# Retuned attention slot schedule (max-row turns, look-ahead, order of loads and stores), coarser expert-weight ring loads, and shorter Pool subtractions in the weight split

A Trainium2 kernel in raw Bass, reviewed for correctness before it was run.

## The reference

~~~python
import numpy as np
import jax
import jax.numpy as jnp
def _softmax(x, axis=-1):
    return jax.nn.softmax(x, axis=axis)
def _gelu(x):
    return jax.nn.gelu(x, approximate=True)
def _silu(x):
    return jax.nn.silu(x)
def _sigmoid(x):
    return jax.nn.sigmoid(x)
def _layernorm(x, axis=-1, eps=1e-05):
    m = jnp.mean(x, axis=axis, keepdims=True)
    v = jnp.var(x, axis=axis, keepdims=True)
    return (x - m) / jnp.sqrt(v + eps)
def _scatter_add(tgt, idx, src, axis=0):
    return tgt.at[idx].add(src)
def _segment_sum(src, seg, n):
    return jax.ops.segment_sum(src, seg, n)
kernel_name = 'mk_adj_ffn_d2_adj_r2_f5fae4'
def setup_inputs(seed: int=0):
    np.random.seed(seed)
    _w = jnp.asarray
    def _rec_inputs():
        import jax
        import jax.numpy as jnp
        _gk = jax.random.key(seed)
        x = -0.0002928 + 1 * jax.random.normal(jax.random.fold_in(_gk, 1), (1354, 256), jnp.float32)
        _w = (1.0 + jnp.arange(1354, dtype=jnp.float32)) ** (-0.5)
        _w = _w / _w.mean()
        _pij = jnp.clip(0.0014771 * _w[:, None] * _w[None, :], 0.0, 1.0)
        _a = jax.random.uniform(jax.random.fold_in(_gk, 2), (1354, 1354)) < _pij
        _a = jnp.logical_or(_a, jnp.eye(1354, dtype=bool))
        _af = _a.astype(jnp.float32)
        _af = _af * jax.random.uniform(jax.random.fold_in(_gk, 3), (1354, 1354), jnp.float32, 0.05, 1)
        adj = _af
        return (x, adj)
    x, adj = _rec_inputs()
    def _L0_gnn_setup():
        import jax, jax.numpy as jnp
        import numpy as np
        N = 4096
        D = 256
        key = jax.random.key(seed)
        k1, k2 = jax.random.split(key)
        inp = jax.random.normal(k1, (N, D), dtype=jnp.float32)
        A = jax.random.uniform(k2, (N, N), dtype=jnp.float32)
        W = jnp.ones((D,), dtype=jnp.float32)
        return {'input': inp, 'A': A, 'W': W}
    _L0_gnn_all = _L0_gnn_setup()
    _L0_gnn_in = {k: v for k, v in _L0_gnn_all.items() if k in ('W',)}
    del _L0_gnn_all
    def _L0_ffn_setup():
        import jax, jax.numpy as jnp
        import numpy as np
        D_MODEL = 256
        D_FF = 1024
        N_HEADS = 8
        N_EXPERTS = 8
        TOP_K = 2
        CAPACITY_FACTOR = 1.6
        BATCH = 2048
        SEQ = 16
        LN_EPS = 1e-05
        def _layernorm(x, g, b):
            mu = x.mean(-1, keepdims=True)
            var = ((x - mu) ** 2).mean(-1, keepdims=True)
            return (x - mu) * jax.lax.rsqrt(var + LN_EPS) * g + b
        def _moe(xf, router_w, router_b, w1, b1, w2, b2):
            T = xf.shape[0]
            probs = jax.nn.softmax(xf @ router_w + router_b, axis=-1)
            _, topk_idx = jax.lax.top_k(probs, TOP_K)
            capacity = int(np.ceil(T * CAPACITY_FACTOR / N_EXPERTS))
            out = jnp.zeros_like(xf)
            tok = jnp.arange(T)
            for i in range(N_EXPERTS):
                mask = (topk_idx == i).any(-1)
                pos = jnp.where(mask, tok, T)
                sel = jnp.sort(pos)[:capacity]
                xi = xf[jnp.minimum(sel, T - 1)]
                hi = jax.nn.gelu(xi @ w1[i] + b1[i], approximate=False)
                yi = hi @ w2[i] + b2[i]
                out = out.at[sel].set(yi, mode='drop')
            return out
        key = jax.random.key(seed)
        ks = jax.random.split(key, 24)
        s = 0.02
        d, f, e = (D_MODEL, D_FF, N_EXPERTS)
        inp = {'x': jax.random.normal(ks[0], (BATCH, SEQ, d), dtype=jnp.float32), 'ln1_g': jnp.ones((d,), jnp.float32), 'ln1_b': jnp.zeros((d,), jnp.float32), 'ln2_g': jnp.ones((d,), jnp.float32), 'ln2_b': jnp.zeros((d,), jnp.float32), 'wq': jax.random.normal(ks[1], (d, d)) * s, 'bq': jnp.zeros((d,)), 'wk': jax.random.normal(ks[2], (d, d)) * s, 'bk': jnp.zeros((d,)), 'wv': jax.random.normal(ks[3], (d, d)) * s, 'bv': jnp.zeros((d,)), 'wo': jax.random.normal(ks[4], (d, d)) * s, 'bo': jnp.zeros((d,)), 'router_w': jax.random.normal(ks[5], (d, e)) * s, 'router_b': jnp.zeros((e,)), 'w1': jax.random.normal(ks[6], (e, d, f)) * s, 'b1': jnp.zeros((e, f)), 'w2': jax.random.normal(ks[7], (e, f, d)) * s, 'b2': jnp.zeros((e, d))}
        return inp
    _L0_ffn_all = _L0_ffn_setup()
    _L0_ffn_in = {k: v for k, v in _L0_ffn_all.items() if k in ('ln1_g', 'ln1_b', 'ln2_g', 'ln2_b', 'wq', 'bq', 'wk', 'bk', 'wv', 'bv', 'wo', 'bo', 'router_w', 'router_b', 'w1', 'b1', 'w2', 'b2')}
    del _L0_ffn_all
    def _L1_gnn_setup():
        import jax, jax.numpy as jnp
        import numpy as np
        N, IN_DIM, OUT_DIM = (4096, 256, 256)
        ALPHA = 0.2
        EPS = 1e-09
        key = jax.random.key(seed)
        k1, k2, k3, k4, k5 = jax.random.split(key, 5)
        feat = jax.random.normal(k1, (N, IN_DIM), dtype=jnp.float32)
        counting_attn = jax.random.uniform(k2, (N, N), dtype=jnp.float32)
        W = jax.random.normal(k3, (IN_DIM, OUT_DIM), dtype=jnp.float32) / np.sqrt(IN_DIM)
        attn_l = jax.random.normal(k4, (OUT_DIM, 1), dtype=jnp.float32) * 0.1
        attn_r = jax.random.normal(k5, (OUT_DIM, 1), dtype=jnp.float32) * 0.1
        return {'feat': feat, 'counting_attn': counting_attn, 'W': W, 'attn_l': attn_l, 'attn_r': attn_r}
    _L1_gnn_all = _L1_gnn_setup()
    _L1_gnn_in = {k: v for k, v in _L1_gnn_all.items() if k in ('W', 'attn_l', 'attn_r')}
    del _L1_gnn_all
    def _L1_ffn_setup():
        import jax, jax.numpy as jnp
        import numpy as np
        NUM_EXPERTS = 8
        TOP_K = 2
        HIDDEN = 256
        INTERMEDIATE = 1024
        BATCH, SEQ = (8, 1024)
        key = jax.random.key(seed)
        ks = jax.random.split(key, 7)
        s_in = 1.0 / np.sqrt(HIDDEN)
        s_mid = 1.0 / np.sqrt(INTERMEDIATE)
        return {'x': jax.random.normal(ks[0], (BATCH, SEQ, HIDDEN), jnp.float32), 'Wg': jax.random.normal(ks[1], (HIDDEN, NUM_EXPERTS), jnp.float32) * s_in, 'bg': jnp.zeros((NUM_EXPERTS,), jnp.float32), 'W1': jax.random.normal(ks[2], (NUM_EXPERTS, HIDDEN, INTERMEDIATE), jnp.float32) * s_in, 'b1': jnp.zeros((NUM_EXPERTS, INTERMEDIATE), jnp.float32), 'W2': jax.random.normal(ks[3], (NUM_EXPERTS, INTERMEDIATE, HIDDEN), jnp.float32) * s_mid, 'b2': jnp.zeros((NUM_EXPERTS, HIDDEN), jnp.float32)}
    _L1_ffn_all = _L1_ffn_setup()
    _L1_ffn_in = {k: v for k, v in _L1_ffn_all.items() if k in ('Wg', 'bg', 'W1', 'b1', 'W2', 'b2')}
    del _L1_ffn_all
    return {'x': x, 'adj': adj, 'L0_gnn_W': _L0_gnn_in['W'], 'L0_ffn_ln1_g': _L0_ffn_in['ln1_g'], 'L0_ffn_ln1_b': _L0_ffn_in['ln1_b'], 'L0_ffn_ln2_g': _L0_ffn_in['ln2_g'], 'L0_ffn_ln2_b': _L0_ffn_in['ln2_b'], 'L0_ffn_wq': _L0_ffn_in['wq'], 'L0_ffn_bq': _L0_ffn_in['bq'], 'L0_ffn_wk': _L0_ffn_in['wk'], 'L0_ffn_bk': _L0_ffn_in['bk'], 'L0_ffn_wv': _L0_ffn_in['wv'], 'L0_ffn_bv': _L0_ffn_in['bv'], 'L0_ffn_wo': _L0_ffn_in['wo'], 'L0_ffn_bo': _L0_ffn_in['bo'], 'L0_ffn_router_w': _L0_ffn_in['router_w'], 'L0_ffn_router_b': _L0_ffn_in['router_b'], 'L0_ffn_w1': _L0_ffn_in['w1'], 'L0_ffn_b1': _L0_ffn_in['b1'], 'L0_ffn_w2': _L0_ffn_in['w2'], 'L0_ffn_b2': _L0_ffn_in['b2'], 'L1_gnn_W': _L1_gnn_in['W'], 'L1_gnn_attn_l': _L1_gnn_in['attn_l'], 'L1_gnn_attn_r': _L1_gnn_in['attn_r'], 'L1_ffn_Wg': _L1_ffn_in['Wg'], 'L1_ffn_bg': _L1_ffn_in['bg'], 'L1_ffn_W1': _L1_ffn_in['W1'], 'L1_ffn_b1': _L1_ffn_in['b1'], 'L1_ffn_W2': _L1_ffn_in['W2'], 'L1_ffn_b2': _L1_ffn_in['b2']}
def reference(x, adj, L0_gnn_W, L0_ffn_ln1_g, L0_ffn_ln1_b, L0_ffn_ln2_g, L0_ffn_ln2_b, L0_ffn_wq, L0_ffn_bq, L0_ffn_wk, L0_ffn_bk, L0_ffn_wv, L0_ffn_bv, L0_ffn_wo, L0_ffn_bo, L0_ffn_router_w, L0_ffn_router_b, L0_ffn_w1, L0_ffn_b1, L0_ffn_w2, L0_ffn_b2, L1_gnn_W, L1_gnn_attn_l, L1_gnn_attn_r, L1_ffn_Wg, L1_ffn_bg, L1_ffn_W1, L1_ffn_b1, L1_ffn_W2, L1_ffn_b2):
    import jax
    import jax.numpy as jnp
    def _L0_gnn_ref(input, A, W):
        import jax, jax.numpy as jnp
        import numpy as np
        N = 4096
        D = 256
        hidden = input * W
        return A @ hidden
    def _L0_ffn_ref(x, ln1_g, ln1_b, ln2_g, ln2_b, wq, bq, wk, bk, wv, bv, wo, bo, router_w, router_b, w1, b1, w2, b2):
        import jax, jax.numpy as jnp
        import numpy as np
        D_MODEL = 256
        D_FF = 1024
        N_HEADS = 8
        N_EXPERTS = 8
        TOP_K = 2
        CAPACITY_FACTOR = 1.6
        BATCH = 2048
        SEQ = 16
        LN_EPS = 1e-05
        def _layernorm(x, g, b):
            mu = x.mean(-1, keepdims=True)
            var = ((x - mu) ** 2).mean(-1, keepdims=True)
            return (x - mu) * jax.lax.rsqrt(var + LN_EPS) * g + b
        def _moe(xf, router_w, router_b, w1, b1, w2, b2):
            T = xf.shape[0]
            probs = jax.nn.softmax(xf @ router_w + router_b, axis=-1)
            _, topk_idx = jax.lax.top_k(probs, TOP_K)
            capacity = int(np.ceil(T * CAPACITY_FACTOR / N_EXPERTS))
            out = jnp.zeros_like(xf)
            tok = jnp.arange(T)
            for i in range(N_EXPERTS):
                mask = (topk_idx == i).any(-1)
                pos = jnp.where(mask, tok, T)
                sel = jnp.sort(pos)[:capacity]
                xi = xf[jnp.minimum(sel, T - 1)]
                hi = jax.nn.gelu(xi @ w1[i] + b1[i], approximate=False)
                yi = hi @ w2[i] + b2[i]
                out = out.at[sel].set(yi, mode='drop')
            return out
        B, S, D = x.shape
        dk = D // N_HEADS
        h = _layernorm(x, ln1_g, ln1_b)
        q = (h @ wq + bq).reshape(B, S, N_HEADS, dk)
        k = (h @ wk + bk).reshape(B, S, N_HEADS, dk)
        v = (h @ wv + bv).reshape(B, S, N_HEADS, dk)
        scores = jnp.einsum('bqhd,bkhd->bhqk', q, k) / np.sqrt(dk).astype(np.float32)
        attn = jax.nn.softmax(scores, axis=-1)
        ctx = jnp.einsum('bhqk,bkhd->bqhd', attn, v).reshape(B, S, D)
        x = x + ctx @ wo + bo
        h2 = _layernorm(x, ln2_g, ln2_b)
        moe_out = _moe(h2.reshape(-1, D), router_w, router_b, w1, b1, w2, b2)
        return x + moe_out.reshape(B, S, D)
    def _L1_gnn_ref(feat, counting_attn, W, attn_l, attn_r):
        import jax, jax.numpy as jnp
        import numpy as np
        N, IN_DIM, OUT_DIM = (4096, 256, 256)
        ALPHA = 0.2
        EPS = 1e-09
        h = feat @ W
        a1 = h @ attn_l
        a2 = h @ attn_r
        a = jax.nn.leaky_relu(a1 + a2.T, ALPHA)
        a = a - jnp.max(a, axis=1, keepdims=True)
        nomi = jnp.exp(a) * counting_attn
        deno = jnp.sum(nomi, axis=1, keepdims=True)
        a_nor = nomi / (deno + EPS)
        ret = jax.nn.elu(a_nor @ h)
        return ret
    def _L1_ffn_ref(x, Wg, bg, W1, b1, W2, b2):
        import jax, jax.numpy as jnp
        import numpy as np
        NUM_EXPERTS = 8
        TOP_K = 2
        HIDDEN = 256
        INTERMEDIATE = 1024
        BATCH, SEQ = (8, 1024)
        B, S, H = x.shape
        xf = x.reshape(B * S, H)
        logits = xf @ Wg + bg
        probs = jax.nn.softmax(logits, axis=-1)
        _, top_idx = jax.lax.top_k(probs, TOP_K)
        mask = jnp.any(top_idx[:, :, None] == jnp.arange(NUM_EXPERTS)[None, None, :], axis=1)
        comb = probs * mask.astype(probs.dtype)
        out = jnp.zeros_like(xf)
        for e in range(NUM_EXPERTS):
            h = jax.nn.gelu(xf @ W1[e] + b1[e])
            y = h @ W2[e] + b2[e]
            out = out + comb[:, e:e + 1] * y
        return out.reshape(B, S, H)
    x = x + _L0_gnn_ref(_layernorm(x, axis=-1), adj, L0_gnn_W)
    x = x + _L0_ffn_ref(_layernorm(x, axis=-1)[None], L0_ffn_ln1_g, L0_ffn_ln1_b, L0_ffn_ln2_g, L0_ffn_ln2_b, L0_ffn_wq, L0_ffn_bq, L0_ffn_wk, L0_ffn_bk, L0_ffn_wv, L0_ffn_bv, L0_ffn_wo, L0_ffn_bo, L0_ffn_router_w, L0_ffn_router_b, L0_ffn_w1, L0_ffn_b1, L0_ffn_w2, L0_ffn_b2)[0]
    x = x + _L1_gnn_ref(_layernorm(x, axis=-1), adj, L1_gnn_W, L1_gnn_attn_l, L1_gnn_attn_r)
    x = x + _L1_ffn_ref(_layernorm(x, axis=-1)[None], L1_ffn_Wg, L1_ffn_bg, L1_ffn_W1, L1_ffn_b1, L1_ffn_W2, L1_ffn_b2)[0]
    return x
_drawn_inputs = setup_inputs
def setup_inputs(seed=0):
    import zlib
    import numpy as np
    out = dict(_drawn_inputs(seed))
    spreads = {'L0_gnn_W': (1.0, 0.2),
     'L0_ffn_ln1_g': (1.0, 0.6),
     'L0_ffn_ln1_b': (0.0, 0.77),
     'L0_ffn_ln2_g': (1.0, 0.2),
     'L0_ffn_ln2_b': (0.0, 0.287),
     'L0_ffn_bq': (0.0, 0.8),
     'L0_ffn_bk': (0.0, 2.0),
     'L0_ffn_bv': (0.0, 0.436),
     'L0_ffn_bo': (0.0, 0.283),
     'L0_ffn_router_b': (0.0, 0.1),
     'L0_ffn_b1': (0.0, 0.584),
     'L0_ffn_b2': (0.0, 0.366),
     'L1_ffn_bg': (0.0, 0.363),
     'L1_ffn_b1': (0.0, 0.748),
     'L1_ffn_b2': (0.0, 0.509)}
    factors = {'L0_ffn_wq': 8.0,
     'L0_ffn_wk': 8.0,
     'L0_ffn_wv': 7.384,
     'L0_ffn_wo': 2.88,
     'L1_gnn_attn_l': 3.589}
    for name, (base, spread) in spreads.items():
        noise = np.random.default_rng([zlib.crc32(name.encode()), seed]).standard_normal(out[name].shape)
        drawn = base * np.exp(spread * noise) if base else spread * noise
        out[name] = jnp.asarray(drawn.astype(out[name].dtype))
    for name, factor in factors.items():
        out[name] = (out[name] * factor).astype(out[name].dtype)
    return out
~~~

## The kernel before

This version passed the check below.

Parts that the change does not touch are left out, as marked.

~~~python
from contextlib import ExitStack
import numpy as np
import concourse.bass as bass
from concourse import mybir
F32 = mybir.dt.float32
F32R = mybir.dt.float32r
BF16 = mybir.dt.bfloat16
I32 = mybir.dt.int32
ALU = mybir.AluOpType
ACT = mybir.ActivationFunctionType
AX_X = mybir.AxisListType.X
P = 128
N = 1354
D = 256
DT = D // P
T = -(-N // P)
NP = T * P
LAST = N - (T - 1) * P
H = 8
DK = D // H
QC = 452
QB = 4
THIRDS = 3
COVER = THIRDS * QC
PARTS = (4, 4, 3)
NC4 = NP // QB
KB = 3
KC = 452
E = 8
F = 1024
FT = F // P
CAP = int(np.ceil(N * 1.6 / E))
CAPP = CAP + CAP % 2
CT = -(-CAPP // P)
CREM = CAPP - (CT - 1) * P
SLOTS0 = E * CAPP
TILES1 = (2 * N + E * (P - 1)) // P
SLOTS1 = TILES1 * P
ROW = D + 1 + E
AWAY = 4096.0
WCOLS = DT * F + FT * D + FT + DT
B1AT = DT * F + FT * D
B2AT = B1AT + FT
W1COLS = B2AT
RING = 4
SPLIT = 1024
PIECES = 8
SLOTCOLS = 2 * B1AT
LO1 = DT * F
AT2 = 2 * DT * F
FAR = 1.0e6
UNDER = -87.3365
EPS = 1e-5
SCALE = float(1.0 / np.sqrt(np.float32(DK)))
GA = 8
GB = T - GA
X_PARTS = ((0, 4), (4, 8), (8, T))
C_ID = 0
C_TRI = C_ID + P
C_VALID = C_TRI + P
C_LT = C_VALID + T
C_OFF = C_LT + E * E
C_LE = C_OFF + E
C_K = C_LE + E * E
C_TILE = C_K + T
C_TOK = C_TILE + TILES1 + 1
C_SPARE = C_TOK + T
C_END = C_SPARE + 1
V_G1, V_B1, V_G2, V_B2, V_BQ, V_BK = (2 * i for i in range(6))
V_RB, V_GB = 12, 13
V_END = 14
def shape_constants():
    c = np.zeros((P, C_END), np.float32)
    c[:, C_ID:C_ID + P] = np.eye(P)
    c[:, C_TRI:C_TRI + P] = np.triu(np.ones((P, P)), 1)
    tok = np.arange(T)[None, :] * P + np.arange(P)[:, None]
    c[:, C_VALID:C_VALID + T] = tok < N
    j, i = np.meshgrid(np.arange(E), np.arange(E), indexing="ij")
    c[:, C_LT:C_LT + E * E] = (j < i).reshape(1, -1)
    c[:, C_OFF:C_OFF + E] = np.arange(E) * CAPP + 1
    c[:, C_LE:C_LE + E * E] = (i <= j).reshape(1, -1)
    c[:, C_K:C_K + T] = np.arange(T) * P
    c[:, C_K] = -1
    c[:, C_TILE:C_TILE + TILES1 + 1] = np.arange(TILES1 + 1)
    c[:, C_TOK:C_TOK + T] = tok - AWAY
    c[:, C_SPARE] = NP + np.arange(P)
    return c
def build_program(nc, a, out):
    with ExitStack() as ctx:
# ... lines 90 to 93 left out
        def place(name, shape, dtype=F32, parts=P):
            offsets[name] = cursor[0]
            size = int(np.prod(shape)) * (2 if dtype == BF16 else 4)
            t = nc.alloc_sbuf_tensor_at(name, [parts] + list(shape), dtype, offset=cursor[0])
            cursor[0] += -(-size // 32) * 32
# ... lines 99 to 182 left out
        m_rows = place("m_rows", [P], F32R, 2 * T)
        part_hi = place("part_hi", [SPLIT], F32R)
        cursor[0] = offsets["lgt"]
        part = [place(f"part{i}", [SPLIT]) for i in range(2)]
        cursor[0] = offsets["lgt"]
        part_lo = [place(f"part_lo{i}", [SPLIT], F32R) for i in range(2)]
        assert cursor[0] <= offsets["mask"]
        cursor[0] = offsets["expo0"]
# ... lines 191 to 257 left out
        ps = ctx.enter_context(nc.psum_tensor("ps", [P, 8, 512], F32))
# ... lines 259 to 262 left out
        def scratch(name, shape):
            return nc.dram_tensor(name, shape, F32, kind="Internal").ap()
# ... lines 265 to 268 left out
        def sem(name):
            return ctx.enter_context(nc.semaphore(name))
# ... lines 271 to 347 left out
        WAL_DONE, MAX_TURNED, MAX_SPREAD, COMB_TURNED = 1, 2, 3, 4
# ... lines 349 to 368 left out
        s_part = [sem(f"weight_part_loaded{i}") for i in range(2)]
        s_part_split = sem("weight_part_split_step")
        s_hi_out = sem("weight_part_high_written")
        s_lo_out = [sem(f"weight_part_low_written{i}") for i in range(2)]
# ... lines 373 to 385 left out
        s_y1 = sem("y1_ready")
        s_y1a = sem("y1_first_half_scaled")
        s_share = sem("row_shares_multiplied")
        s_goal = sem("row_goals_ready")
        s_sum0 = sem("sums_begun")
        s_sum = sem("tile_added_to_sums")
        s_combt = sem("comb_t_ready")
        s_b2 = sem("b2_products_done")
        s_x2 = sem("layer0_tile_summed")
        s_out = sem("output_written")
        s_b2_add = sem("b2_added")
        qk_chunks = [(hi_d, lo_d, mt, c) for mt in range(DT) for hi_d, lo_d in ((q_hi_d, q_lo_d), (k_hi_d, k_lo_d))
                     for c in range(QB)]
        HALF = len(qk_chunks) // 2
        def qk_bank(n):
            return n if n < HALF else 3 + (n - HALF) % 5
        def qk_pieces(n):
            hi_d, lo_d, mt, c = qk_chunks[n]
            if hi_d is q_hi_d or c < QB - 1:
                return ((0, NC4, qk_bank(n)),)
            return ((0, N - c * NC4, qk_bank(n)), (N - c * NC4, NC4, qk_bank(n - c)))
        def qk_bias(n):
            hi_d, lo_d, mt, c = qk_chunks[n]
            v = (V_BQ if hi_d is q_hi_d else V_BK) + mt
            return vecs[:, v:v + 1]
        w_l0_b2 = [b[:, FT:FT + DT] for b in b_l0]
        W1 = slice(0, DT * F)
        W2 = slice(DT * F, B1AT)
        hg_flat = u_or_h[:, 0:T * D]
        UNITS = THIRDS * T
        CHUNKS = T * KB
        WTS = 16 * 8
        PARTS1 = E * B1AT // SPLIT
        PRIMED = 1
        primed = [s_exp, s_av, s_cr, *s_cout, s_h0, s_hlo, s_y0_ps, s_yt, s_yo_ps, s_yo, *s_ys,
                  s_g1, s_y1_ps, s_y1, s_ring]
        block = ctx.enter_context(nc.Block())
        GROUPS = [range(third * T + sum(PARTS[:n]), third * T + sum(PARTS[:n + 1]))
                  for third in range(H * THIRDS) for n in range(len(PARTS))]
        TURN = [(h + 1) * CHUNKS + h + min(2, (H - 1 - h) * CHUNKS) for h in range(H)]
        SLOTS = H * CHUNKS + H
        def chunk_of(slot):
            return divmod(slot - sum(at < slot for at in TURN), CHUNKS)
        FILL = TURN[0] + 7
        BESIDE = 4
        AHEAD = 8
        def slots_by(phase):
            return min(SLOTS, FILL + -(-SLOTS * (phase + 1) // len(GROUPS)) + min(phase + 1, AHEAD))
        YT_AT = 3
        @block.sync
        def _(sp):
            for n, (lo, hi) in enumerate(X_PARTS):
                sp.dma_start(x_res[:, lo:hi, :], a["x"][lo * P:hi * P, :].rearrange("(t p) d -> p t d", p=P)).then_inc(s_x[n], 16)
            sp.dma_start(const[:, :], a["const"]).then_inc(s_const, 16)
            sp.dma_start(rows[:, :, :].rearrange("p a d -> p (a d)"),
                         a["rows"].partition_broadcast(P)).then_inc(s_const, 16)
            adj = a["adj_t"].rearrange("(t p) n -> t p n", p=P)
            for j in range(3):
                sp.dma_start(adj0[j][:, :], adj[j]).then_inc(s_adj0[j], 16)
            for name, dst in (("vecs", vecs[:, :]), ("w_attn", w_attn[:, :, :, :]), ("w_graph", w_graph[:, :, 0:D]),
                              ("w_graph_t", w_graph_t[:, :, :]), ("attn_lr", attn_lr[:, :, :]),
                              ("w_router", w_router[:, :, :, :]), ("b2_l1", b2_l1[:, :])):
                sp.dma_start(dst, a[name]).then_inc(s_wts, 16)
            sp.dma_start(b1_l1[:, :, :], a["w_l1"][:, :, B1AT:W1COLS]).then_inc(s_wts, 16)
            def load_row(slots, loaded, readers, j, k):
                sp.wait_ge(readers, j - 2)
                sp.dma_start(slots[k][:, :], adj[j]).then_inc(loaded[k], 16)
            for j in range(3, T):
                load_row(adj0, s_adj0, s_alo, j, j % 3)
            sp.wait_ge(s_zero, 1)
            sp.dma_start(xs0_d.rearrange("(k p) d -> p k d", p=P),
                         zeros[:, None, 0:D].to_broadcast([P, SLOTS0 // P, D])).then_inc(s_zfill, 16)
            sp.dma_start(xs1_d.rearrange("(k p) d -> p k d", p=P),
                         zeros[:, None, :].to_broadcast([P, TILES1, ROW])).then_inc(s_zfill, 16)
            sp.dma_start(sum_d[NP:NP + P, :], zeros[:, 0:D]).then_inc(s_zfill, 16)
            sp.wait_ge(s_g0_row, T)
            for e in range(2):
                sp.dma_start(w_l0[e][:, :], a["w_l0"][e]).then_inc(s_w0[e], 16)
            def store_qk(n):
                hi_d, lo_d, mt, c = qk_chunks[n]
                there = (slice(mt * P, mt * P + P), slice(c * NC4, c * NC4 + NC4))
                sp.wait_ge(s_qk_hi, n + 1)
                sp.dma_start(hi_d[there], proj_hi[n % 3].bitcast(F32)[:, :]).then_inc(s_qk_out[n % 3], 16)
                sp.wait_ge(s_qk_lo, n + 1)
                sp.dma_start(lo_d[there], proj_lo[n % 3].bitcast(F32)[:, :]).then_inc(s_qk_out[n % 3], 16)
# ... lines 471 to 476 left out
            def load_stack(h):
                k, rows_at = h % 3, slice(h * DK, (h + 1) * DK)
                for b, src in enumerate((q_hi_d, q_hi_d, q_lo_d)):
                    sp.dma_start(q_st[k].bitcast(F32)[b * DK:(b + 1) * DK, :], src[rows_at, :]).then_inc(s_stack[k], 16)
                for b, src in enumerate((k_hi_d, k_lo_d, k_hi_d)):
                    sp.dma_start(k_st[k].bitcast(F32)[b * DK:(b + 1) * DK, :], src[rows_at, :]).then_inc(s_stack[k], 16)
            def load_values(k, h):
                sp.dma_start(v_st[k][:, :, 0:DK], v_all[:, :, h * DK:(h + 1) * DK]).then_inc(s_v_st[k], 16)
            def load_max(h):
                sp.wait_ge(s_mx, TURN[h] + 1)
                sp.dma_start(q_st[h % 3].bitcast(F32)[3 * DK:3 * DK + 2, :].rearrange("c (t p) -> c t p", p=P),
                             m_rows.bitcast(F32)[:, :]).then_inc(s_mload[h % 3], 16)
            load_stack(0)
            load_stack(1)
            sp.wait_ge(s_v, T)
            load_values(0, 0)
            load_values(1, 1)
            for n in range(HALF, 2 * HALF):
                store_qk(n)
            load_max(0)
            load_stack(2)
            def store_third(h, third):
                rows_at = slice((h % 4) * DK, (h % 4 + 1) * DK)
                cols = slice(third * QC, (third + 1) * QC)
                n = h * THIRDS + third
                if n == 0:
                    sp.wait_ge(s_pad, 1)
                sp.wait_ge(s_cr, PRIMED + n + 1)
                for b, dst in enumerate((ctx_even, den_even, ctx_odd, den_odd)):
                    sp.dma_start(dst[rows_at, h // 4, cols],
                                 ctx_raw[n % 2][b * DK:(b + 1) * DK, :]).then_inc(s_cout[n % 2], 16)
            for h in range(H):
                if h >= 1:
                    if h + 2 < H:
                        if h + 2 == H // 2:
                            stored(2 * HALF)
                        sp.wait_ge(s_s2, h * UNITS)
                        load_stack(h + 2)
                    store_third(h - 1, 2)
                    if h + 1 < H:
                        load_values((h + 1) % 2, h + 1)
                store_third(h, 0)
                store_third(h, 1)
                if h + 1 < H:
                    load_max(h + 1)
            store_third(H - 1, 2)
            def load_xs0(k, e):
                sp.dma_start(xs0[k][:, 0:CT - 1, :], xs0_d[bass.ds(e * CAPP, (CT - 1) * P), :]
                             .rearrange("(c p) d -> p c d", p=P)).then_inc(s_xs0[k], 16)
                sp.dma_start(xs0[k][0:CREM, CT - 1, :],
                             xs0_d[bass.ds(e * CAPP + (CT - 1) * P, CREM), :]).then_inc(s_xs0[k], 16)
            sp.wait_ge(s_scat, 16 * T)
            load_xs0(0, 0)
            load_xs0(1, 1)
            def experts(i, last):
                for k in range(2):
                    e = i * 2 + k
                    if not last:
                        sp.wait_ge(s_w1lo, e + 1)
                        sp.wait_ge(s_w2lo, e + 1)
                        sp.dma_start(w_l0[k][:, :], a["w_l0"][bass.ds(e + 2, 1), :, :]
                                     .rearrange("a p n -> p (a n)")).then_inc(s_w0[k], 16)
                        sp.wait_ge(s_xt_ps, e + 1)
                        load_xs0(k, e + 2)
                    sp.wait_ge(s_yo, PRIMED + e + 1)
                    sp.dma_start(ys0_d[bass.ds(e * CAPP, (CT - 1) * P), :].rearrange("(c p) d -> p c d", p=P),
                                 y0[k][:, 0:CT - 1, :]).then_inc(s_ys[k], 16)
                    sp.dma_start(ys0_d[bass.ds(e * CAPP + (CT - 1) * P, CREM), :],
                                 y0[k][0:CREM, CT - 1, :]).then_inc(s_ys[k], 16)
            with sp.Fori(0, E // 2 - 1) as i:
                experts(i, False)
            experts(E // 2 - 1, True)
            sp.wait_ge(s_y0_ps, PRIMED + E)
            for j in range(3):
                sp.dma_start(adj1[j][:, :], adj[j]).then_inc(s_adj1[j], 16)
            for t in range(T):
                sp.wait_ge(s_gath[t], 16)
            sp.wait_ge(s_hi_out, 16 * PARTS1)
            for k in range(2):
                sp.wait_ge(s_lo_out[k], 16 * (PARTS1 // 2))
            sp.dma_start(w_ring.bitcast(F32)[:, RING // 2:RING, :], w_split_d[:, RING // 2:RING, :]).then_inc(s_w1, 16)
            with sp.Fori(0, (T - 3) // 3) as i:
                for k in range(3):
                    load_row(adj1, s_adj1, s_w, i * 3 + (3 + k), k)
            for j in range(3 + (T - 3) // 3 * 3, T):
# ... lines 562 to 568 left out
            for e in range(RING, E):
                due = sp.value_load(ends_due[0:1, e - RING:e - RING + 1], min_val=PRIMED + 1, max_val=PRIMED + TILES1)
                sp.wait_ge(s_y1_ps, due)
                for c in range(PIECES):
                    cols = slice(c * SLOTCOLS // PIECES, (c + 1) * SLOTCOLS // PIECES)
                    sp.dma_start(w_ring.bitcast(F32)[:, e - RING, cols], w_split_d[:, e, cols]).then_inc(s_ring, 16)
                    sp.wait_ge(s_ring, PRIMED + 16 * ((e - RING) * PIECES + c + 1))
            sp.wait_ge(s_sum, 16 * TILES1)
            even = N // 64 * 64
# ... lines 578 to 582 left out
        def _(pool):
# ... lines 584 to 589 left out
                pool.memset(v_st[k][:, 0:T - 1, DK:2 * DK], 1.0).then_inc(s_vz, 1)
                pool.memset(v_st[k][:, T - 1, DK:2 * DK], 0.0).then_inc(s_vz, 1)
            pool.wait_ge(s_vz, 5)
            for k in range(2):
                pool.memset(v_st[k][0:LAST, T - 1, DK:2 * DK], 1.0).then_inc(s_vz, 1)
            for k in range(3):
                pool.memset(k_st[k].bitcast(F32)[3 * DK:3 * DK + 2, :], 1.0).then_inc(s_kone, 1)
            pool.wait_ge(s_vz, 7)
            pool.wait_ge(s_kone, 3)
            for n in range(HALF, 2 * HALF):
                pool.wait_ge(s_qk_hi, n + 1)
                pool.tensor_tensor(proj_lo[n % 3][:, :], proj[n % 3][:, :], proj_hi[n % 3].bitcast(F32)[:, :],
                                   ALU.subtract).then_inc(s_qk_lo, 1)
            pool.memset(ctx_even[:, :, COVER:NP], 0.0).then_inc(s_pad, 1)
            def load_part(n):
                e, c = divmod(n, B1AT // SPLIT)
                if n >= 2:
                    pool.wait_ge(s_lo_out[n % 2], 16 * (n // 2))
                pool.dma_start(part[n % 2][:, :], a["w_l1"][:, e, c * SPLIT:(c + 1) * SPLIT]).then_inc(s_part[n % 2], 16)
            def split_rows(n, low):
                e, c = divmod(n, B1AT // SPLIT)
                if c < DT * F // SPLIT:
                    return w_split_d[:, e, LO1 * low + c * SPLIT:LO1 * low + (c + 1) * SPLIT]
                at = AT2 + 2 * (c * SPLIT - DT * F)
                return w_split_d[:, e, at:at + 2 * SPLIT].rearrange("p (f b n) -> p f b n", b=2, n=D)[:, :, low, :]
            def shaped(n, tile):
                c = n % (B1AT // SPLIT)
                return tile[:, :] if c < DT * F // SPLIT else tile[:, :].rearrange("p (f n) -> p f n", n=D)
            load_part(0)
            for n in range(PARTS1):
                k = n % 2
                pool.wait_ge(s_part[k], 16 * (n // 2 + 1))
                if n:
                    pool.wait_ge(s_hi_out, 16 * n)
                pool.tensor_copy(part_hi[:, :], part[k][:, :]).then_inc(s_part_split, 1)
                pool.wait_ge(s_part_split, 2 * n + 1)
                pool.dma_start(split_rows(n, 0), shaped(n, part_hi.bitcast(F32))).then_inc(s_hi_out, 16)
                if n + 1 < PARTS1:
                    load_part(n + 1)
                pool.tensor_tensor(part_lo[k][:, :], part[k][:, :], part_hi.bitcast(F32)[:, :],
                                   ALU.subtract).then_inc(s_part_split, 1)
                pool.wait_ge(s_part_split, 2 * n + 2)
                pool.dma_start(split_rows(n, 1), shaped(n, part_lo[k].bitcast(F32))).then_inc(s_lo_out[k], 16)
            pool.wait_ge(s_hi_out, 16 * PARTS1)
            pool.wait_ge(s_zfill, 48)
            pool.wait_ge(s_norm_dve, normed_dve(3))
            pool.wait_ge(s_norm_act, normed_act(3))
            pool.wait_ge(s_idx, 1)
            for t in range(T):
                pool.indirect_dma_start(
                    out=xs0_d[:, :], out_offset=bass.IndirectOffsetOnAxis(ap=idx[:, 0, t:t + 1], axis=0),
                    in_=nat[:, t, :], in_offset=None, bounds_check=SLOTS0 - 1, oob_is_err=False).then_inc(s_scat, 16)
            pool.wait_ge(s_u2, T)
            pool.tensor_tensor(x_res[:, :, :], x_res[:, :, :], u[:, :, :], ALU.add).then_inc(s_x1u, 1)
            pool.wait_ge(s_scat, 16 * T)
            pool.memset(nat[:, :, :], 0.0).then_inc(s_gz, 1)
            pool.wait_ge(s_gz, 1)
            for k in range(2):
                pool.wait_ge(s_ys[k], PRIMED + 32 * (E // 2))
            for t in range(T):
                pool.indirect_dma_start(
                    out=nat[:, t, :], out_offset=None, in_=ys0_d[:, :],
                    in_offset=bass.IndirectOffsetOnAxis(ap=idx[:, 0, t:t + 1], axis=0),
                    bounds_check=SLOTS0 - 1, oob_is_err=False).then_inc(s_gath[t], 16)
            pool.wait_ge(s_norm_dve, normed_dve(5))
            pool.wait_ge(s_norm_act, normed_act(5))
            for n in range(2):
                pool.wait_ge(s_idx, 2 + n)
                for t in range(T):
                    pool.indirect_dma_start(
                        out=xs1_d[:, :], out_offset=bass.IndirectOffsetOnAxis(ap=idx[:, n, t:t + 1], axis=0),
                        in_=sent[:, t, :], in_offset=None, bounds_check=SLOTS1 - 1,
                        oob_is_err=False).then_inc(s_scat1, 16)
            def load_rows1(t):
                if t >= 3:
                    pool.wait_ge(s_x1_ps, t - 2)
                    pool.wait_ge(s_goal, t - 2)
                pool.dma_start(x1t[t % 3][:, :], xs1_d[t * P:(t + 1) * P, :]).then_inc(s_x1l[t % 3], 16)
            pool.wait_ge(s_scat1, 2 * 16 * T)
            for t in range(5):
# ... lines 670 to 682 left out
        def _(act):
# ... lines 684 to 686 left out
            def turned(r, g, b):
                for n in range(3):
                    lo, hi = 4 * n * P, min(4 * n + 4, T) * P
                    act.wait_ge(s_tr, 6 * r + 2 * n + 1)
                    if g is None:
                        act.activation(nt[:, 0, lo:hi], ps[:, 2 * n, 0:hi - lo], ACT.Identity).then_inc(s_tr_act, 1)
                    else:
                        act.activation(nt[:, 0, lo:hi], ps[:, 2 * n, 0:hi - lo], ACT.Identity,
                                       bias=vecs[:, b:b + 1], scale=vecs[:, g:g + 1]).then_inc(s_tr_act, 1)
# ... lines 696 to 712 left out
            def qk_high(n):
# ... lines 714 to 716 left out
                for lo, hi, bank in qk_pieces(n):
                    if n >= HALF:
                        act.activation(proj[n % 3][:, lo:hi], ps[:, bank, 0:hi - lo], ACT.Identity, bias=qk_bias(n))
                    last = act.activation(proj_hi[n % 3][:, lo:hi], ps[:, bank, 0:hi - lo], ACT.Identity, bias=qk_bias(n))
                last.then_inc(s_qk_hi, 1)
            for n in range(HALF):
                qk_high(n)
# ... lines 724 to 764 left out
            def expert0(i, k, first=False, more=True):
                e = i * 2 + k
                act.wait_ge(s_w1lo, e + 1)
                for f in range(FT):
# ... lines 769 to 772 left out
                    if f == YT_AT and not first:
                        rows_out(e - 1, 1 - k, i * 32 if k else i * 32 - 32)
                if more:
                    act.wait_ge(s_y0_ps, PRIMED + e)
                    weights_high(1 - k, i * 16 + (16 if k == 0 else 32))
                act.wait_ge(s_y0_ps, PRIMED + e + 1)
                act.wait_ge(s_yo_ps, PRIMED + e)
                for c in range(DT):
                    last = act.activation(y0_t[:, c, :], ps[:, 4 + c, 0:CAPP], ACT.Identity, bias=w_l0_b2[k][:, c:c + 1])
                last.then_inc(s_yt, 1)
            expert0(0, 0, first=True)
            expert0(0, 1)
# ... lines 785 to 800 left out
            for n in range(3):
                lo, hi = 4 * n * P, min(4 * n + 4, T) * P
                for c in range(2):
                    act.wait_ge(s_clip, 2 * n + c + 1)
# ... lines 805 to 817 left out
            for n in range(2):
                act.wait_ge(s_elu, n + 1)
                lo, hi = ((0, GA), (GA, T))[n]
                ef = hg_flat[:, lo * D:hi * D] if n else elu_exp[:, :]
                act.activation(ef, ef, ACT.Exp).then_inc(s_eexp, 1)
            root(6)
# ... lines 824 to 828 left out
            def gelu1(t, k, first=False):
# ... lines 830 to 833 left out
                for f in range(FT):
                    last = act.activation(h1[:, f, :], ps[:, 4 + f // 4, (f % 4) * P:(f % 4 + 1) * P],
                                          ACT.Gelu_apprx_tanh, bias=b1_l1[:, bass.ds(e, 1), f])
                last.then_inc(s_h1f, 1)
                act.wait_ge(s_h1f, t + 1)
                if not first:
# ... lines 840 to 848 left out
        def _(pe):
            def turn(r, k, src=nat):
                for n in range(3):
                    pe.wait_ge(s_norm_dve, normed_dve(k, min(4 * n + 3, T - 1)))
                    pe.wait_ge(s_norm_act, normed_act(k, min(4 * n + 3, T - 1)))
                    for c in range(DT):
                        for t in range(4 * n, min(4 * n + 4, T)):
                            last = pe.transpose(ps[:, 2 * n + c, (t - 4 * n) * P:(t - 4 * n + 1) * P],
                                                src[:, t, c * P:(c + 1) * P], ident)
                        last.then_inc(s_tr, 1)
            def turned(r):
                pe.wait_ge(s_tr_act, 3 * r + 3)
# ... lines 861 to 880 left out
            def qk_product(n):
                hi_d, lo_d, mt, c = qk_chunks[n]
                w = w_attn[:, 0 if hi_d is q_hi_d else 1, :, :]
                if n >= HALF + 5:
                    pe.wait_ge(s_qk_hi, n - 4)
# ... lines 886 to 891 left out
            for t in range(T):
                if t < 8:
                    pe.wait_ge(s_qk_lo, 4 * (t // 4) + 4)
                else:
                    pe.wait_ge(s_v, t - 7)
                for kt in range(DT):
# ... lines 898 to 900 left out
            def fill_slot(i):
                if i >= 3:
                    pe.wait_ge(s_mx, i - 2)
                if i in TURN:
                    pe.wait_ge(s_hl, TURN.index(i) + 1)
                    pe.transpose(ps[0:2 * T, i % 3, 0:P], m_hl.bitcast(F32)[:, :], ident).then_inc(s_s1, 1)
                else:
                    h, n = chunk_of(i)
                    if n == 0:
# ... lines 910 to 928 left out
            def group_values(group):
# ... lines 930 to 935 left out
                for g in group:
                    if g % T == T - 1:
                        values(g, 0, 0, QC // 2)
                        values(g, 1, QC // 2, QC).then_inc(s_av, 1)
                    else:
                        values(g, g % T % 2, 0, QC).then_inc(s_av, 1)
            pe.wait_ge(s_v, T)
# ... lines 943 to 953 left out
            for j, group in enumerate(GROUPS):
                slots = list(range(slots_by(j - 1) if j else FILL, slots_by(j)))
                for g in GROUPS[j + 1] if j + 1 < len(GROUPS) else ():
                    if slots:
                        fill_slot(slots.pop(0))
# ... lines 959 to 962 left out
            for t in range(T):
                pe.wait_ge(s_ctx, 2 + min((t * P + P - 1) // QC, THIRDS - 1))
                if t >= 8:
                    pe.wait_ge(s_u2, t - 7)
# ... lines 967 to 994 left out
            def xs_in(k, e, need):
                pe.wait_ge(s_xs0[k], need)
                pe.wait_ge(s_xt, e)
                for c in range(DT):
                    for s in range(CT):
                        w = P if s < CT - 1 else CREM
                        mm = pe.transpose(ps[:, c, s * P:s * P + w], xs0[k][0:w, s, c * P:(c + 1) * P],
                                          const[0:w, C_ID:C_ID + w])
                mm.then_inc(s_xt_ps, 1)
            def exact(out, k, at, hi, lo, first, last):
                w_cols = slice(at, at + P)
                pe.matmul(out, w_hi[k][:, w_cols], hi, start=first, stop=False)
                pe.matmul(out, w_hi[k][:, w_cols], lo, start=False, stop=False)
                return pe.matmul(out, w_lo[k][:, w_cols], hi, start=False, stop=last)
            def rows_out(e):
                pe.wait_ge(s_yt, PRIMED + e + 1)
                pe.wait_ge(s_yo, PRIMED + e)
                for s in range(CT):
                    w = P if s < CT - 1 else CREM
                    for c in range(DT):
                        mm = pe.transpose(ps[0:w, 6 + s // 2, (s % 2) * D + c * P:(s % 2) * D + (c + 1) * P],
                                          y0_t[:, c, s * P:s * P + w], ident)
                mm.then_inc(s_yo_ps, 1)
            def expert0(i, k, first=False, more=True):
# ... lines 1019 to 1029 left out
                if more:
                    xs_in(1 - k, e + 1, i * 32 + (32 if k == 0 else 64))
                pe.wait_ge(s_w2lo, e + 1)
                for c in range(DT):
# ... lines 1034 to 1063 left out
            def spread(n):
                lo, hi = 4 * n * P, min(4 * n + 4, T) * P
                for kt in range(DT):
                    mm = pe.matmul(ps[:, 3 + n, 0:hi - lo], left_wide[:, kt, :], nt[:, kt, lo:hi],
# ... lines 1068 to 1175 left out
        def _(dve):
# ... lines 1177 to 1197 left out
            def normed(src, dst, masked=False):
# ... lines 1199 to 1201 left out
                for t in range(0, T, 2):
                    last = apply(t, src, dst)
                    if masked and t == T - 1:
                        step(last)
                        last = dve.tensor_scalar(dst[:, t, :], dst[:, t, :], valid[:, t:t + 1], None, ALU.mult)
                    last.then_inc(s_norm_dve, 1)
            def turned(r, g, b):
                for n in range(3):
# ... lines 1210 to 1224 left out
            for t in range(T):
# ... lines 1226 to 1228 left out
                step(dve.tensor_copy(hid_hi[:, t, :], nat[:, t, :]))
                dve.tensor_tensor(hid_lo[:, t, :], nat[:, t, :], hid_hi.bitcast(F32)[:, t, :], ALU.subtract).then_inc(s_hid, 1)
                dve.wait_ge(s_ahi, t + 1)
                dve.tensor_tensor(adj_lo[t % 2][:, :], adj0[t % 3][:, :], adj_hi[t % 2].bitcast(F32)[:, :],
                                  ALU.subtract).then_inc(s_alo, 1)
            dve.tensor_copy(tri_b[:, :], const[:, C_TRI:C_TRI + P])
            dve.wait_ge(s_ones, 1)
# ... lines 1236 to 1257 left out
            def qk_low(n):
                dve.wait_ge(s_qk_hi, n + 1)
                for lo, hi, bank in qk_pieces(n):
                    last = dve.scalar_tensor_tensor(out=proj_lo[n % 3][:, lo:hi], in0=ps[:, bank, 0:hi - lo], scalar=qk_bias(n),
                                                    in1=proj_hi[n % 3].bitcast(F32)[:, lo:hi], op0=ALU.add, op1=ALU.subtract)
                last.then_inc(s_qk_lo, 1)
            for n in range(HALF):
                qk_low(n)
# ... lines 1266 to 1282 left out
            def neg_max(h, i):
# ... lines 1284 to 1288 left out
                dve.scalar_tensor_tensor(out=m_hl[:, T:2 * T], in0=negm[:, :], scalar=-1.0, in1=m_hl.bitcast(F32)[:, 0:T],
                                         op0=ALU.mult, op1=ALU.subtract).then_inc(s_hl, 1)
            def normalize(c, cols, placed):
                for n in placed:
# ... lines 1293 to 1363 left out
            def xs_t(e):
                dve.wait_ge(s_xt_ps, e + 1)
                for c in range(DT):
                    last = dve.tensor_scalar(xs_t_all[:, c, :], ps[:, c, 0:CAPP], vecs[:, V_G2 + c:V_G2 + c + 1],
                                             vecs[:, V_B2 + c:V_B2 + c + 1], ALU.mult, ALU.add)
                last.then_inc(s_xs_f, 1)
                dve.wait_ge(s_xs_f, e + 1)
                dve.tensor_copy(xs_hi[:, :, :], xs_t_all[:, :, :]).then_inc(s_xs_hi, 1)
                dve.wait_ge(s_xs_hi, e + 1)
                dve.tensor_tensor(xs_lo[:, :, :], xs_t_all[:, :, :], xs_hi.bitcast(F32)[:, :, :],
                                  ALU.subtract).then_inc(s_xt, 1)
            def first_low(e, k):
                dve.wait_ge(s_whi, e * 2 + 1)
                dve.tensor_copy(b_l0[k][:, :], w_l0[k][:, B1AT:WCOLS])
                dve.tensor_tensor(w_lo[k][:, W1], w_l0[k][:, W1], w_hi[k].bitcast(F32)[:, W1],
                                  ALU.subtract).then_inc(s_w1lo, 1)
            def second_low(e, k):
                dve.wait_ge(s_whi, e * 2 + 2)
                dve.tensor_tensor(w_lo[k][:, W2], w_l0[k][:, W2], w_hi[k].bitcast(F32)[:, W2],
                                  ALU.subtract).then_inc(s_w2lo, 1)
            def expert0(i, k, more=True):
                e = i * 2 + k
                for f in range(FT):
# ... lines 1387 to 1391 left out
                    dve.tensor_tensor(h_lo[:, f, :], h0[f % 2][:, :], h_hi.bitcast(F32)[:, f, :],
                                      ALU.subtract).then_inc(s_hlo, 1)
                if more:
                    xs_t(e + 1)
# ... lines 1396 to 1429 left out
            step(dve.tensor_copy(a_all[:, :], ps[:, 6, 0:1]))
            dve.tensor_scalar(agap[:, :], a12[:, :, 1], a_all[:, :], None, ALU.subtract).then_inc(s_am, 1)
            for n in range(3):
                lo, hi = 4 * n * P, min(4 * n + 4, T) * P
                dve.wait_ge(s_a1, n + 1)
                for c in range(2):
                    dve.tensor_scalar(pq_rows[:, c, lo:hi], ps[:, 3 + n, 0:hi - lo], a_all[:, :], 0.0,
                                      ALU.add, (ALU.min, ALU.max)[c]).then_inc(s_clip, 1)
            dve.wait_ge(s_pq, 6)
            def weigh(j, k, loaded):
# ... lines 1440 to 1460 left out
            def elu(n, lo, hi):
# ... lines 1462 to 1464 left out
                xf = x_res[:, lo:hi, :].rearrange("p t d -> p (t d)")
                dve.tensor_scalar(ef, zf, 0.0, None, ALU.min).then_inc(s_elu, 1)
                dve.wait_ge(s_eexp, n + 1)
                step(dve.scalar_tensor_tensor(out=zf, in0=zf, scalar=0.0, in1=ef, op0=ALU.max, op1=ALU.add))
# ... lines 1469 to 1524 left out
            step(dve.tensor_scalar(loads, texp[:, :], 1.0 - RING, 0.0, ALU.add, ALU.max))
            dve.tensor_scalar(tile_need[:, :], loads, 16.0 * PIECES, float(PRIMED), ALU.mult, ALU.add).then_inc(s_te, 1)
            dve.wait_ge(s_small, COMB_TURNED)
            for n in range(3):
                lo, hi = 4 * n * P, min(4 * n + 4, T) * P
                last = dve.tensor_copy(comb_t[:, lo:hi], ps[0:E, n, 0:hi - lo])
            last.then_inc(s_combt, 1)
            for t in range(T):
                dve.wait_ge(s_b2, t + 1)
# ... lines 1534 to 1543 left out
            def x1_split(t):
# ... lines 1545 to 1548 left out
                dve.wait_ge(s_x1hi, t + 1)
                dve.tensor_tensor(x1_lo[:, :, :], turned_x, x1_hi.bitcast(F32)[:, :, :], ALU.subtract).then_inc(s_x1t, 1)
            def h1_low(t, k):
                dve.wait_ge(s_h1, t + 1)
                dve.tensor_tensor(h1_lo[k][:, :, :], h1[:, :, :], h1_hi[k].bitcast(F32)[:, :, :],
                                  ALU.subtract).then_inc(s_h1lo, 1)
            def h1_copy(t):
                dve.wait_ge(s_h1_ps, t + 1)
# ... lines 1557 to 1605 left out
def kernel(**inputs):
# ... lines 1607 to 1635 left out
    aps = {k: nc.dram_tensor(k, v.shape, mybir.dt.from_np(v.dtype), kind="ExternalInput").ap() for k, v in arrays.items()}
    out = nc.dram_tensor("out", (N, D), F32, kind="ExternalOutput").ap()
# ... lines 1638 to 1640 left out
~~~

## The change

The change shortens stalls in the attention phase. It lets score-maximum chunks run further ahead, moves the transpose of each later head's maxima (the last head's apart) two chunks later, and issues the load of those maxima before the middle third of the previous head is stored. The layer-1 ring reloads use three larger DMAs per expert instead of eight. The Pool subtraction that forms the low weight parts is issued as two half-width instructions, so each one holds the SBUF port shared with VectorE for less time.

~~~diff
--- before.py
+++ after.py
@@ -43,9 +43,9 @@
 B2AT = B1AT + FT
 W1COLS = B2AT
 RING = 4
 SPLIT = 1024
-PIECES = 8
+PIECES = 3
 SLOTCOLS = 2 * B1AT
 LO1 = DT * F
 AT2 = 2 * DT * F
 FAR = 1.0e6
@@ -421,15 +421,15 @@
                   s_g1, s_y1_ps, s_y1, s_ring]
         block = ctx.enter_context(nc.Block())
         GROUPS = [range(third * T + sum(PARTS[:n]), third * T + sum(PARTS[:n + 1]))
                   for third in range(H * THIRDS) for n in range(len(PARTS))]
-        TURN = [(h + 1) * CHUNKS + h + min(2, (H - 1 - h) * CHUNKS) for h in range(H)]
+        TURN = [(h + 1) * CHUNKS + h + min(4 if h else 2, (H - 1 - h) * CHUNKS) for h in range(H)]
         SLOTS = H * CHUNKS + H
         def chunk_of(slot):
             return divmod(slot - sum(at < slot for at in TURN), CHUNKS)
         FILL = TURN[0] + 7
         BESIDE = 4
-        AHEAD = 8
+        AHEAD = 14
         def slots_by(phase):
             return min(SLOTS, FILL + -(-SLOTS * (phase + 1) // len(GROUPS)) + min(phase + 1, AHEAD))
         YT_AT = 3
         @block.sync
@@ -515,11 +515,11 @@
                     store_third(h - 1, 2)
                     if h + 1 < H:
                         load_values((h + 1) % 2, h + 1)
                 store_third(h, 0)
-                store_third(h, 1)
                 if h + 1 < H:
                     load_max(h + 1)
+                store_third(h, 1)
             store_third(H - 1, 2)
             def load_xs0(k, e):
                 sp.dma_start(xs0[k][:, 0:CT - 1, :], xs0_d[bass.ds(e * CAPP, (CT - 1) * P), :]
                              .rearrange("(c p) d -> p c d", p=P)).then_inc(s_xs0[k], 16)
@@ -625,10 +625,12 @@
                 pool.wait_ge(s_part_split, 2 * n + 1)
                 pool.dma_start(split_rows(n, 0), shaped(n, part_hi.bitcast(F32))).then_inc(s_hi_out, 16)
                 if n + 1 < PARTS1:
                     load_part(n + 1)
-                pool.tensor_tensor(part_lo[k][:, :], part[k][:, :], part_hi.bitcast(F32)[:, :],
-                                   ALU.subtract).then_inc(s_part_split, 1)
+                for half in (slice(0, SPLIT // 2), slice(SPLIT // 2, SPLIT)):
+                    last = pool.tensor_tensor(part_lo[k][:, half], part[k][:, half], part_hi.bitcast(F32)[:, half],
+                                              ALU.subtract)
+                last.then_inc(s_part_split, 1)
                 pool.wait_ge(s_part_split, 2 * n + 2)
                 pool.dma_start(split_rows(n, 1), shaped(n, part_lo[k].bitcast(F32))).then_inc(s_lo_out[k], 16)
             pool.wait_ge(s_hi_out, 16 * PARTS1)
             pool.wait_ge(s_zfill, 48)
~~~

## The check

The check is the build for the chip, then a run in the instruction-level simulator with its race detector on. The run must end, and the outputs must be finite and agree with the reference within bounds. The ways it can end:

A. it passes
B. a data race: two accesses to the same memory (SBUF, PSUM or DRAM) that nothing orders, a PSUM bank conflict among them
C. a semaphore race: a wait that different increments can meet, or an increment or clear that is not ordered with a wait and can change what the wait sees
D. deadlock or hang: instructions wait on each other for ever, whether the build finds the cycle, the simulator stops, or the run times out
E. NaN or inf turns up in an output or on the way
F. wrong values: finite, but they differ from the reference by more than the check allows
G. a read of memory that was never written or still holds another tile's data, or an access out of bounds
H. the build refuses the kernel: no space, an operand or instruction that the hardware rules do not allow, or a check of the builder such as low-precision accumulation
I. the chip stops the program with an error

## The review, before the run

**Ring pieces.** `SLOTCOLS` is 8192. The bounds `c * SLOTCOLS // PIECES` are 0, 2730, 5461 and 8192, so the uneven slices cover every column once. SP waits for `PRIMED + 16 * ((e - RING) * PIECES + c + 1)`, which is 1+16 up to 1+192. The consumer's need is `loads * 16 * PIECES + PRIMED`, from the same constant. The first reloaded expert needs 49 and the last needs 193. Slot reuse is still guarded by `sp.wait_ge(s_y1_ps, due)`. All offsets are multiples of 4 bytes. Safe.

**Turn slots.** `CHUNKS` is 33 and `SLOTS` is 272. `TURN` becomes 35, 71, 105, ..., 241, 271: all distinct, with the last one on the final slot. `chunk_of(67)` gives (2, 0) and `chunk_of(72)` gives (2, 4), so no chunk is lost or repeated. `TURN[0]` and `FILL` (42) do not move, so the prologue is unchanged. Banks remain `i % 3`, guarded by `pe.wait_ge(s_mx, i - 2)`.

**Look-ahead against loaded stacks.** Head h+2's first chunk is slot 34h+67.
- For h≥2, `slots_by` reaches it in phase 9h+2. For h=1 it is phase 12, and for h=0 phase 5.
- `load_stack(h + 2)` waits only for `s_s2 >= h * UNITS`, which PE completes in phase 9h-2. Everything before it in SP's order is also available by then.
- Phases with more slots than units already existed with `AHEAD = 8`: phase 1 had five slots against three units. Leftover slots must therefore already be handled.

**Swap of `load_max(h + 1)` and `store_third(h, 1)`.** This is the main deadlock suspicion.
- Slot `TURN[h + 1]` = 34h+71 is filled in phase 6 for h=0 (`slots_by(5)` = 71, so it is the first slot there). It is filled in phase 13 for h=1 (`slots_by(12)` = 105) and in phase 9h+3 for h≥2.
- Until the load passes, third 3h+1 is not stored, so its `ctx_raw` buffer is held. The next user of that parity is third 3h+3, which finishes only in phase 9h+11.
- Third 3h+2 uses the other parity, and `store_third(h, 0)` is still issued before the load. No cycle appears.
- The write to `q_st[(h+1) % 3]` rows 96:98 must follow head h-2's second scores. SP's `s_s2` wait in iteration h-1 covers that without the `s_cr` wait that now comes later.
- `m_rows` is a single buffer. The PE slot for `TURN[h+1]` follows the first of head h's second scores, which needs the maxima of head h loaded. The order survives even if the hidden DVE code relied on it.

The DVE slot loop and the uses of `BESIDE` are not shown. The first phase of a third supplies four or five slots until they run out at 272 in phase 56. `BESIDE = 4` itself does not change.

**Pool halves.** `part_lo[k]` lies on the same bytes as `part[k]`, so the subtraction is in place. The halves are disjoint, and neither reads what the other writes. There is still one increment per pair, so `2 * n + 1` and `2 * n + 2` stay exact over `PARTS1` = 32 trips.

The first half has no increment of its own, yet the store reads both halves after waiting for the second. The Trainium skill's GPSIMD Engine Reference says each core starts the next instruction after finishing its share of the previous one, and that completion needs all eight cores. The second completion therefore implies the first. The passing kernel already relies on in-order completion on other engines: on ScalarE, `proj` is written without an increment before the signalled `proj_hi`.

The place that deserves the least trust is this unsignalled Pool write. The shown Pool code otherwise signals every compute instruction, so it gives no precedent for the detector's view of Pool.

**Numerics.** The same values are computed in the same precision. No new uninitialised read appears.

Chances: A 72%, B 12%, C 2%, D 8%, E 0.5%, F 2%, G 1%, H 2%, I 0.5%.

Forecast: A

## The result

The version passed the check. It also gave the right result on a Trainium2 chip.

## An earlier try

An earlier version of this change failed with a semaphore race:

~~~text
SemaphoreRace: SP (I-690) waits for semaphore $223 w_ring_reloaded >= 17, which can be met by SP (I-687) (incremented it to 17) and also by SP (I-688) (incremented it to 33): on hardware the wait may pass after either.
~~~

From that version to this one:

~~~diff
--- before.py
+++ after.py
@@ -38,19 +38,19 @@
 SLOTS1 = TILES1 * P
 ROW = D + 1 + E
 AWAY = 4096.0
 WCOLS = DT * F + FT * D + FT + DT
 B1AT = DT * F + FT * D
 B2AT = B1AT + FT
 W1COLS = B2AT
 RING = 4
 SPLIT = 1024
-PIECES = 8
+PIECES = 3
 SLOTCOLS = 2 * B1AT
 LO1 = DT * F
 AT2 = 2 * DT * F
 FAR = 1.0e6
 UNDER = -87.3365
 EPS = 1e-5
 SCALE = float(1.0 / np.sqrt(np.float32(DK)))
 GA = 8
 GB = T - GA
@@ -566,21 +566,19 @@
             sp.dma_start(sum_d[0:NP, :].rearrange("(t p) d -> p t d", p=P), x_res[:, :, :]).then_inc(s_sum0, 16)
             sp.wait_ge(s_te, 1)
             sp.wait_ge(s_w1, 32)
             for e in range(RING, E):
                 due = sp.value_load(ends_due[0:1, e - RING:e - RING + 1], min_val=PRIMED + 1, max_val=PRIMED + TILES1)
                 sp.wait_ge(s_y1_ps, due)
                 for c in range(PIECES):
                     cols = slice(c * SLOTCOLS // PIECES, (c + 1) * SLOTCOLS // PIECES)
                     sp.dma_start(w_ring.bitcast(F32)[:, e - RING, cols], w_split_d[:, e, cols]).then_inc(s_ring, 16)
-                    if 0 < c < PIECES - 1:
-                        sp.wait_ge(s_ring, PRIMED + 16 * ((e - RING) * PIECES + c))
-                sp.wait_ge(s_ring, PRIMED + 16 * (e - RING + 1) * PIECES)
+                    sp.wait_ge(s_ring, PRIMED + 16 * ((e - RING) * PIECES + c + 1))
             sp.wait_ge(s_sum, 16 * TILES1)
             even = N // 64 * 64
             sp.dma_start(out[0:even, :].rearrange("(a b) d -> a (b d)", a=64),
                          sum_d[0:even, :].rearrange("(a b) d -> a (b d)", a=64)).then_inc(s_out, 16)
             sp.dma_start(out[even:N, :], sum_d[even:N, :]).then_inc(s_out, 16)
             sp.wait_ge(s_out, 2 * 16)
         @block.gpsimd
         def _(pool):
             for s in primed:
~~~

## Which parts matter

Each of these was run through the same check:

- the change without its part at lines 47 to 47 (from `PIECES = 8`) of the kernel before: passed the check
- the change without its part at lines 425 to 425 (from `TURN = [(h + 1) * CHUNKS + h + min(2, (H - 1 - h) * CHUNKS) for h in r`) of the kernel before: passed the check
- the change without its part at lines 629 to 630 (from `pool.tensor_tensor(part_lo[k][:, :], part[k][:, :], part_hi.bitcast(F3`) of the kernel before: passed the check

## Why

**Ring reloads.** The earlier try decides this part. It issued piece `c` and, for middle pieces, waited only for the piece before it: `sp.wait_ge(s_ring, PRIMED + 16 * ((e - RING) * PIECES + c))`. At `e = RING`, `c = 1` the threshold is 1 + 16 = 17, and the DMAs of pieces 0 and 1 are both in flight on `s_ring`. The tool reported that 17 "can be met by SP (I-687) (incremented it to 17) and also by SP (I-688) (incremented it to 33)".

This version waits for the piece just issued: `sp.wait_ge(s_ring, PRIMED + 16 * ((e - RING) * PIECES + c + 1))`. In this loop one DMA on `s_ring` is in flight at a time, so each of SP's thresholds has one source. The run with `PIECES = 8` kept passed. It differs from the earlier try only in the wait lines, so the wait's position cured the race and the piece count did not. Trailing the wait by one piece again is the slip that breaks it.

**Ring counts.** `PIECES` appears in the slice bounds, the SP waits and the DVE line `dve.tensor_scalar(tile_need[:, :], loads, 16.0 * PIECES, float(PRIMED), ...)`. With 3 pieces the value climbs to 193, which is the last expert's need. A literal 8 left in the DVE line would ask for 513, which never comes (not run). The bounds 0, 2730, 5461 and 8192 cover the whole slot. Computing `c * (SLOTCOLS // PIECES)` would leave the last two columns unloaded (not run).

**Turn slots.** `TURN` is 35, 71, 105, ..., 241, 271, and the last slot is 271. The clamp `min(4 if h else 2, (H - 1 - h) * CHUNKS)` gives the last head 0 extra. Without the clamp its turn would be 275, outside the 272 slots, and `load_max`'s wait for 276 could not be met (not run).

**`load_max` before the middle third.** In SP order, iteration h now issues `store_third(h, 0)`, `load_max(h + 1)`, `store_third(h, 1)`.
- PE finishes third 3h in phase 9h+2 and third 3h+1 in phase 9h+5.
- The turn slot 34h+71 is filled in phase 9h+3 for h = 2 to 5 and in phase 13 for h=1, so SP's waits come due in the order of the phases in which PE reaches them.
- For h=6 the turn slot is 271. It is filled in phase 56, the phase in which third 18 ends, and third 19 ends in phase 59.
- For h=0 the phases are 2, 6 and 5. The store of third 1 is held until phase 6, and its `ctx_raw` half is next needed by third 3, which ends in phase 11.

The store delay therefore closes no cycle. Head h+1's second scores start in phase 9h+8, after the load can go.

The load writes rows 96:98 of `q_st[(h + 1) % 3]`, last used by head h-2. The line `sp.wait_ge(s_s2, h * UNITS)`, which in iteration h-1 waits for (h-1) * 33, already covers that head.

**Look-ahead of 14.** Head h+2's first chunk is reached in phase 9h+2 for h≥2. `load_stack(h + 2)` waits for `s_s2` at h * 33, which PE completes in phase 9h-2 (for h=2 it also follows `stored(2 * HALF)`, whose body is not shown). The last wait before it in SP's order, the store of third 3h-2, comes due in phase 9h-4. The stack load is therefore released before PE reaches the chunk.

**Pool halves.** The halves are disjoint, and `part_lo[k]` overlays `part[k]` element for element. `last.then_inc(s_part_split, 1)` keeps one increment per pair, so `2 * n + 2` stays exact. The detector accepted the unsignalled first half. An increment on both halves would make `2 * n + 2` true after the first half at n = 0, and earlier still in later trips (not run).

**Not settled.** No run leaves out `AHEAD = 14` or the swap by itself. The other three parts were each left out and passed, so none of them by itself is needed to pass the check. The consumers of `tile_need` and the DVE slot loop are in omitted lines. No timing is shown.

## On a chip

The result states that this version also gave the right result on a Trainium2 chip. For the unsignalled first Pool half, the Trainium skill's GPSIMD Engine Reference says that each core goes on to the next instruction when its own share is done, and that an instruction completes only when all eight cores are done. That the second half's completion covers the first half's writes is inferred from this; the chip result agrees but does not prove it for every timing.

## The review in hindsight

The forecast was right. The step that decided it was the phase arithmetic for the swap and the look-ahead: slot 34h+71, the parity of `ctx_raw`, and third 3h+3 ending in phase 9h+11. Those numbers close the deadlock suspicion for h up to 5, h=0 included. The review's "phase 9h+3 for h≥2" is wrong for h=6, whose turn slot is 271 and is filled in phase 56, but the earlier phase does no harm.

There is one larger gap. The ring paragraph ended in "Safe" after checking bounds, thresholds and slot reuse, but it never asked how many ring DMAs can be in flight when a threshold is tested. That was the property that made the earlier try fail. The line that settles it was shown: the wait for `c + 1` pieces stands directly after the issue of piece `c`. The 2% given to C fitted the outcome but was not argued.

The place named as least trusted, the unsignalled Pool half, drew no complaint from the detector. The review's argument from per-core order and eight-core completion agrees with that outcome, and it was honest that the shown Pool code gave no precedent.

## What to carry to other kernels

When a load is cut into a different number of pieces, first count how many DMAs on one semaphore are in flight at each wait, and only then check the totals. The Trainium skill's "DMA: Bandwidth & Descriptors" page warns that a later DMA's early engine completions can fill an earlier DMA's count, and the earlier try here was rejected for a wait that two DMAs could meet. When a blocking wait is moved earlier in a queue, write down for each trip the point at which the other engine satisfies it and the point at which the displaced work is next needed; the first and the last trips may differ from the steady state.
